# A change to a kernel

A Trainium2 kernel in raw Bass. Each change is traced through the code before it is run; then its result is given, and at the end why.

## The inputs

From the reference program:

~~~python
kernel_name = 'mk_macaron_d2_jaxref_r8_16af80'
~~~

The reference program's inputs, by name, type and shape:

~~~text
L0_attn_x: float32 [4, 1024, 128]
L0_attn_Wqkv: float32 [384, 128]
L0_attn_Wout: float32 [128, 128]
L0_attn_bout: float32 [128]
L0_ffn_router_w: float32 [8, 128]
L0_ffn_expert_bias: float32 [8]
L0_ffn_w1: float32 [8, 256, 128]
L0_ffn_w3: float32 [8, 256, 128]
L0_ffn_w2: float32 [8, 128, 256]
L0_ffn_sw1: float32 [2, 256, 128]
L0_ffn_sw3: float32 [2, 256, 128]
L0_ffn_sw2: float32 [2, 128, 256]
L1_attn_in_proj_weight: float32 [3072, 128]
L1_attn_in_proj_bias: float32 [3072]
L1_attn_out_proj_weight: float32 [128, 1024]
L1_attn_out_proj_bias: float32 [128]
L1_ffn_w_gate: float32 [352, 128]
L1_ffn_w_up: float32 [352, 128]
L1_ffn_w_down: float32 [128, 352]
~~~

## The kernel

This version passes the check below. Parts that the changes do not touch are left out, as marked.

~~~python
import concourse.bass as bass
from concourse import mybir
from contextlib import ExitStack
F32 = mybir.dt.float32
F32R = mybir.dt.float32r
ALU = mybir.AluOpType
ACT = mybir.ActivationFunctionType
AX = mybir.AxisListType
P = 128
D = 128
NT = 32
QT = 4
W = QT * P
NW = NT // QT
# ... lines 15 to 33 left out
                @block.scalar
                def _(act):
                    for sem in self.sems[2::4]:
                        act.sem_clear(sem)
                @block.sync
                def _(sp):
                    for sem in self.sems[3::4]:
                        sp.sem_clear(sem)
        return self.stack.__exit__(*e)
    def sb(self, name, shape, dt=F32):
        return self.stack.enter_context(self.nc.sbuf_tensor(f"{self.name}_{name}", shape, dt))
    def ps(self, name, shape, dt=F32):
        return self.stack.enter_context(self.nc.psum_tensor(f"{self.name}_{name}", shape, dt))
    def sem(self, name):
        self.sems.append(self.stack.enter_context(self.nc.semaphore(f"{self.name}_{name}")))
        return self.sems[-1]
def need(engine, sem, n):
    if not isinstance(n, int) or n > 0:
        engine.wait_ge(sem, n)
def peeled(engine, n, body):
    body(0)
    with engine.Fori(1, n) as k:
        body(k)
def measure(nc, C, t):
    return nc.vector.bn_stats(C["stats"][:, t * 6:t * 6 + 6], C["X"][:, t * D:(t + 1) * D])
def emit_norm_statistics(nc, C, dve, act_sem, rstd_sem, step_sem, steps, mv, std, rstd, tmp, measured=False, meanwhile=None):
    n, stats = steps, C["stats"]
    if not measured:
        for t in range(NT):
            last = measure(nc, C, t)
        last.then_inc(step_sem, 1)
        n += 1
        dve.wait_ge(step_sem, n)
    for k in range(NT):
        last = nc.vector.bn_aggr(mv[:, 2 * k:2 * k + 2], stats[:, 6 * k:6 * k + 6])
    last.then_inc(step_sem, 1)
    n += 1
    dve.wait_ge(step_sem, n)
    mvv = mv[:, :].rearrange("p (t c) -> p t c", c=2)
    nc.vector.tensor_scalar(tmp[:, 0:NT], mvv[:, :, 1], EPS, None, ALU.add).then_inc(rstd_sem, 1)
    if meanwhile:
        meanwhile()
    dve.wait_ge(act_sem, 1)
    nc.vector.reciprocal(rstd[:, :], std[:, :]).then_inc(step_sem, 1)
    n += 1
    dve.wait_ge(step_sem, n)
    nc.vector.tensor_tensor(tmp[:, NT:2 * NT], rstd[:, :], rstd[:, :], ALU.mult).then_inc(step_sem, 1)
    n += 1
    dve.wait_ge(step_sem, n)
    nc.vector.tensor_tensor(tmp[:, NT:2 * NT], tmp[:, NT:2 * NT], tmp[:, 0:NT], ALU.mult).then_inc(step_sem, 1)
    n += 1
    dve.wait_ge(step_sem, n)
    nc.vector.tensor_scalar(tmp[:, NT:2 * NT], tmp[:, NT:2 * NT], -0.5, 1.5, ALU.mult, ALU.add).then_inc(step_sem, 1)
    n += 1
    dve.wait_ge(step_sem, n)
    nc.vector.tensor_tensor(rstd[:, :], rstd[:, :], tmp[:, NT:2 * NT], ALU.mult).then_inc(step_sem, 1)
    n += 1
    dve.wait_ge(step_sem, n)
    return n
class Steps:
    def __init__(self, engine, sem, base=0):
        self.engine, self.sem, self.base, self.n = engine, sem, base, 0
    def count(self, i):
        self.n += 1
        i.then_inc(self.sem, 1)
    def last_done(self):
        self.engine.wait_ge(self.sem, self.base + self.n)
    def done(self, i):
        self.count(i)
        self.last_done()
E_ROUTED, E_SHARED, HID = 8, 2, 256
E_ALL = E_ROUTED + E_SHARED
GU = 2 * HID
HC = HID // P
BIG = 3.0e38
TOKENS = NT * P
SLOT_TILES = 2 * NT + E_ROUTED
FULL_TILES = NT - E_ROUTED + 1
LAST_FIRST_TILE = NT + E_ROUTED - 1
SLOTS = SLOT_TILES * P
# ... lines 114 to 120 stand in the diff
        self.nc, self.d = nc, C["dram"]
        self.wh, self.wl = (s.sb(n, [P, E_ALL * GU], F32R) for n in ("wh", "wl"))
        self.w2 = s.sb("w2", [P, E_ALL * HC * D])
        self.rw, self.rb = s.sb("rw", [P, 32]), s.sb("rb", [P, E_ROUTED])
def keep_busy(nc, C, bank, n):
    for _ in range(n):
        nc.tensor.matmul(bank, C["identb"][:, :], C["after_query"][:, :], start=True, stop=True, skip_group_check=True)
def moe_stage(nc, C, name, Wt, turn, fp4=None):
    X, ident, xh, xl, rank = C["X"], C["ident"], C["xh"], C["xl"], C["rank"]
    wh, wl, w2, d = Wt.wh, Wt.wl, Wt.w2, C["dram"]
    y_dram, xs_dram = C["y_dram"], C["xs_dram"][turn]
    sent1, sent2, y_sent = C["sent1"], C["sent2"], C["y_sent"]
    HALF1 = 16 * (NT // 2) * (turn + 1)
    SENT = 16 * NT * (turn + 1)
    uses = lambda u: len(range(u, QUADS, RING))
    tiles_of = lambda q: min(QT, SLOT_TILES - q * QT)
    held = lambda u: sum(tiles_of(q) for q in range(u, QUADS, RING))
    landed = lambda u, n: 16 * (turn * held(u) + min(QT * n, held(u)))
    NCHUNK = E_SHARED * HC
    ND = NW * NCHUNK
# ... lines 141 to 154 stand in the diff
        left, left_tiles, from_first, to_last = (s.sb(n, [P, 8]) for n in ("left", "left_tiles", "from_first", "to_last"))
        bounds, owner = s.sb("bounds", [1, 3 * E_ROUTED]), s.sb("owner", [1, SLOT_TILES])
        OWNERS_AT, OWN = (12, 13, 14, 16), SLOT_TILES // 4
        own = s.sb("own", [1, SLOT_TILES], mybir.dt.int32)
        dest = s.sb("dest", [P, 2, NT], mybir.dt.int32)
        ones = s.sb("ones", [P, P])
        sg = [s.sb(f"sg{u}", [P, W]) for u in range(2)]
        h = [s.sb(f"h{u}", [P, W]) for u in range(2)]
        hT = [s.sb(f"hT{u}", [P, 2, HC, P]) for u in range(2)]
        xt = sg + h
        yT = s.sb("yT", [P, W])
        score_rows = [yT[:, :], hT[0][:, :, :, :].rearrange("p u c k -> p (u c k)")]
        router_zeroed, scores_kept, scores_turned = s.sem("router_zeroed"), s.sem("scores_kept"), s.sem("scores_turned")
        xq = [s.sb(f"xq{u}", [P, QT, ROW]) for u in range(RING)]
# ... lines 169 to 174 stand in the diff
        AHEAD = 3
        row_bank = lambda w: (tp[0][:, :], tp[1][:, :], gu[0][:, 0, :], gu[0][:, 1, :])[w % (AHEAD + 1)]
        score_bank = lambda half: gu[1][:, half, :]
        turned_scores = (pm, po)
        warm_table = s.sb("warm_table", [P, 1])
        PIECES, HIGH_AT, LOW_AT = 4, (9, 10, 11, 12), (15, 17, 19, 21)
        piece = lambda i: slice(i * E_ROUTED * GU // PIECES, (i + 1) * E_ROUTED * GU // PIECES)
        sgu_loaded = s.sem("sgu_loaded")
        gu_loaded, w2_loaded, router_loaded, tables_loaded, padded = (
            s.sem(x) for x in ("gu_loaded", "w2_loaded", "router_loaded", "tables_loaded", "padded"))
        w_high, w_low = s.sem("w_high"), s.sem("w_low")
        var_ready, std_ready, step = s.sem("var_ready"), s.sem("std_ready"), s.sem("step")
        xn_ready, xt_in_psum, high_ready, low_ready, routed, copied = (
            s.sem(x) for x in ("xn_ready", "xt_in_psum", "high_ready", "low_ready", "routed", "copied"))
        rstep, gap_ready, exp_ready, gates_ready, counted, summed, owners_ready, dest_ready = (
            s.sem(x) for x in ("rstep", "gap_ready", "exp_ready", "gates_ready", "counted", "summed", "owners_ready", "dest_ready"))
        ones_set, tagged, experts_set = s.sem("ones_set"), s.sem("tagged"), s.sem("experts_set")
        gate_ready, up_ready, silu_ready, h_ready, h_used, yT_ready, y_turned, x_updated = (
            s.sem(x) for x in ("gate_ready", "up_ready", "silu_ready", "h_ready", "h_used", "yT_ready", "y_turned", "x_updated"))
        xq_loaded = [s.sem(f"xq_loaded{u}") for u in range(RING)]
        q_turned, q_high, q_low, gu_ready, q_silu, q_h, h_turned, hT_kept, yq_ready, yq_kept = (
            s.sem(x) for x in ("q_turned", "q_high", "q_low", "gu_ready", "q_silu", "q_h", "h_turned", "hT_kept", "yq_ready", "yq_kept"))
        PARTS = 4
        back = [[s.sem(f"back{k}{u}") for u in range(PARTS)] for k in range(2)]
        first_added, added = s.sem("first_added"), s.sem("added")
        LAST_FIRST = LAST_FIRST_TILE // QT
        ADD_FIRST, BACK_AT = PAIRS - NW, LAST_FIRST + RING
        YB = [XN[:, :, :].rearrange("p t c -> p (t c)")[:, 0:NT * D], raw[:, 0:NT * D]]
        wide = lambda t: t[:, :].unsqueeze(2).to_broadcast([P, NT, 8])
        results = [po, tp[1]]
        TURN_AT = (25, 27)
        turned = lambda q: (pm, tp[1], tp[0])[min(q, 2)]
        if fp4:
            NB = (2 * 3 * P + INNER) // BLK
            fw = s.sb("fw", [P, NB * BLK])
            fwb = fw[:, :].rearrange("p (n b) -> p n b", b=BLK)
            fy, fm = (raw[:, u * NB * BLK:(u + 1) * NB * BLK].rearrange("p (n b) -> p n b", b=BLK) for u in range(2))
            fam, fsc, frs = (tot[:, :, :].rearrange("p e t -> p (e t)")[:, i * NB:(i + 1) * NB] for i in range(3))
            f_loaded, f_step, f_turned = s.sem("f_loaded"), s.sem("f_step"), s.sem("f_turned")
            F_FIRST, F_STEPS = 10, 8
        g_of, up_of = (lambda i: gu[0][:, i, :]), (lambda i: gu[1][:, i, :])
        with nc.Block() as block:
            @block.sync
            def _(sp):
                nr = E_ROUTED * GU
                sp.wait_ge(router_zeroed, 1)
                sp.dma_start(Wt.rw[:, 0:E_ROUTED], d["router_w"]).then_inc(router_loaded, 16)
                sp.dma_start(Wt.rb[:, :], d["router_b"].to_broadcast([P, E_ROUTED])).then_inc(router_loaded, 16)
                sp.dma_start(raw[:, nr:], d["sgu"]).then_inc(sgu_loaded, 16)
                sp.dma_start(raw[:, 0:nr], d["gu"]).then_inc(gu_loaded, 16)
                for dst, src in ((before[:, :], "c_before"), (slot_ids[:, :], "c_slot_ids"),
                                 (ids[:, :, :].rearrange("p k t -> p (k t)"), "c_ids"), (restart[:, :], "c_restart")):
                    sp.dma_start(dst, d[src]).then_inc(tables_loaded, 16)
                sp.dma_start(w2[:, E_ROUTED * HC * D:], d["sw2"]).then_inc(w2_loaded, 16)
                sp.dma_start(w2[:, 0:E_ROUTED * HC * D], d["w2"]).then_inc(w2_loaded, 16)
                sp.dma_start(xs_dram, d["c_pad"]).then_inc(padded, 16)
                def load_back(k, parts=range(PARTS)):
                    for part in parts:
                        c = slice(part * NT * D // PARTS, (part + 1) * NT * D // PARTS)
                        sp.dma_start(YB[k][:, c], y_dram[k * TOKENS:(k + 1) * TOKENS, :].rearrange("(p t) c -> p (t c)", p=P)[:, c]).then_inc(back[k][part], 16)
                if fp4:
                    sp.wait_ge(w_low, 1 + PIECES)
                    sp.wait_ge(f_step, 1)
                    for i, n in enumerate(("w_gate", "w_up")):
                        for c, (a, k) in enumerate(IC):
                            o = (3 * i + c) * P
                            sp.dma_start(fw[0:k, o:o + P], d[n][a:a + k, :]).then_inc(f_loaded, 16)
                    sp.dma_start(fw[:, 6 * P:], d["w_down"]).then_inc(f_loaded, 16)
                for half in range(2):
                    sp.wait_ge(sent1[half], HALF1)
                for q in range(QUADS):
                    if q == FULL_TILES // QT:
                        sp.wait_ge(sent2, SENT)
                    if q >= RING:
                        sp.wait_ge(y_sent[q % RING], landed(q % RING, q // RING))
                    if q in (BACK_AT, BACK_AT + 1):
                        if q == BACK_AT:
                            sp.wait_ge(y_sent[LAST_FIRST % RING], landed(LAST_FIRST % RING, LAST_FIRST // RING + 1))
                        load_back(0, range(2 * (q - BACK_AT), 2 * (q - BACK_AT) + 2))
                    rows_of = xs_dram[q * W:q * W + tiles_of(q) * P, :]
                    sp.dma_start(xq[q % RING][:, 0:tiles_of(q), :], rows_of.rearrange("(j p) c -> p j c", p=P)).then_inc(xq_loaded[q % RING], 16)
                for u in range(RING):
                    sp.wait_ge(y_sent[u], landed(u, uses(u)))
                if fp4:
                    sp.wait_ge(f_step, 1 + F_STEPS)
                load_back(1)
            @block.gpsimd
            def _(pool):
                g_ = nc.gpsimd
                I32 = mybir.dt.int32
# ... lines 265 to 270 stand in the diff
                g_.tensor_scalar(to_last[:, :], rank[:, :], 1.0 * P, -1.0 * P, ALU.mult, ALU.add).then_inc(experts_set, 1)
                pool.wait_ge(tables_loaded, 64)
                g_.tensor_copy(XN[:, :, D:D + 1].bitcast(I32), ids[:, 0, :].unsqueeze(2)).then_inc(tagged, 1)
                g_.memset(XN[:, :, D + 1:D + 2], 1.0).then_inc(tagged, 1)
                pool.wait_ge(tagged, 2)
                pool.wait_ge(xn_ready, NT)
                pool.wait_ge(padded, 16)
                pool.wait_ge(dest_ready, 1)
                for half in range(2):
                    send(0, half, sent1[half])
                pool.wait_ge(gates_ready, 2)
                pool.wait_ge(dest_ready, 2)
                for half in range(2):
                    t = slice(half * NT // 2, (half + 1) * NT // 2)
                    pool.wait_ge(sent1[half], HALF1)
                    g_.tensor_copy(XN[:, t, D:D + 1].bitcast(I32), ids[:, 1, t].unsqueeze(2)).then_inc(tagged, 1)
                    g_.tensor_copy(XN[:, t, D + 1:D + 2], g2[:, t].unsqueeze(2)).then_inc(tagged, 1)
                    pool.wait_ge(tagged, 4 + 2 * half)
                    send(1, half, sent2)
                for j in range(SLOT_TILES):
                    q = j // QT
                    pool.wait_ge(yq_kept, j + 1)
                    pool.wait_ge(xq_loaded[q % RING], 16 * (q // RING + 1))
                    g_.indirect_dma_start(y_dram, bass.IndirectOffsetOnAxis(xq[q % RING][:, j % QT, D:D + 1].bitcast(I32), 0),
                                          yq[q % RING][:, j % QT, :], None).then_inc(y_sent[q % RING], 16)
            @block.tensor
            def _(pe):
                mm = nc.tensor.matmul
                def turn_rows(q):
                    pe.wait_ge(xq_loaded[q % RING], 16 * (q // RING + 1))
                    if q == 0:
                        pe.wait_ge(dest_ready, 2)
                    if q == 2:
                        pe.wait_ge(x_updated, NW)
                    if q > 2:
                        pe.wait_ge(q_low, q)
                    for j in range(tiles_of(q)):
                        last = nc.tensor.transpose(turned(q)[:, j * P:(j + 1) * P], xq[q % RING][:, j, 0:D], ident[:, :])
                    last.then_inc(q_turned, 1)
                def gate_up(r, es):
                    q = r // 2
                    pe.wait_ge(q_low, q + 1)
                    if r == 0:
                        pe.wait_ge(silu_ready, ND)
                        pe.wait_ge(w_low, 1 + PIECES)
                    if r == 1:
                        pe.wait_ge(h_ready, ND)
                    need(pe, q_h, r - 1)
                    for u in range(2):
                        c = slice((2 * (r % 2) + u) * P, (2 * (r % 2) + u + 1) * P)
                        for xv, wt, a, b in ((xqh, wh, True, False), (xql, wh, False, False), (xqh, wl, False, True)):
                            last = mm(gu[r % 2][:, u, :], xv[q % 2][:, c], wt[:, bass.ds(es[u] * GU, GU)], start=a, stop=b)
                    last.then_inc(gu_ready, 1)
                def turn_hidden(r):
                    pe.wait_ge(q_h, r + 1)
                    need(pe, hT_kept, r)
                    for u in range(2):
                        for c in range(HC):
                            o = (u * HC + c) * P
                            last = nc.tensor.transpose(pm[:, o:o + P], h[r % 2][:, o:o + P], ident[:, :])
                    last.then_inc(h_turned, 1)
                def down(r, es):
                    pe.wait_ge(hT_kept, r + 1)
                    if r == 0:
                        pe.wait_ge(yT_ready, NW)
                    need(pe, yq_kept, 2 * (r - 1))
                    for u in range(2):
                        o = u * P
                        for c in range(HC):
                            last = mm(results[r % 2][:, o:o + P], hT[r % 2][:, u, c, :], w2[:, bass.ds(es[u] * (HC * D) + c * D, D)], start=(c == 0), stop=(c == HC - 1), skip_group_check=True)
                    last.then_inc(yq_ready, 1)
                def experts(r):
                    return [pe.value_load(own[0:1, 2 * r + u:2 * r + u + 1], min_val=0, max_val=E_ROUTED - 1) for u in range(2)]
                def shared_gate_up(n):
                    w, i = n // NCHUNK, n % NCHUNK
                    e, c = E_ROUTED + i // HC, i % HC
                    o = e * GU + c * P
                    xw = slice(w * W, (w + 1) * W)
                    need(pe, silu_ready, n - 1)
                    for wt, xv, a, b in ((wh, xh, True, False), (wh, xl, False, False), (wl, xh, False, True)):
# ... lines 351 to 356 left out
                def shared_down(n):
# ... lines 358 to 361 left out
                    o = (E_ROUTED * HC + i) * D
# ... lines 363 to 396 left out
                for n in range(ND):
# ... lines 398 to 402 left out
                    if n in (0, COUNT2):
# ... lines 404 to 407 left out
                        cv = (one1, one2)[k][:, :, :].rearrange("p t e -> p (t e)")
                        mm(pm[:, 0:NT * 8], ones[:, :], cv, start=True, stop=True, skip_group_check=True)
                        mm(pm[:, NT * 8:2 * NT * 8], before[:, :], cv, start=True, stop=True, skip_group_check=True).then_inc(summed, 1)
# ... lines 411 to 441 left out
            def _(act):
# ... lines 443 to 446 left out
                for w in range(NW):
# ... lines 448 to 455 left out
                    if w == 3:
                        act.wait_ge(sgu_loaded, 16)
                        c = slice(E_ROUTED * GU, E_ALL * GU)
# ... lines 459 to 469 left out
                def keep(j):
# ... lines 471 to 473 left out
                    if j % QT == 0:
                        need(act, y_sent[q % RING], landed(q % RING, q // RING))
                    a.activation(yq[q % RING][:, j % QT, :], results[r % 2][:, (j % 2) * P:(j % 2 + 1) * P], ACT.Copy,
                                 scale=xq[q % RING][:, j % QT, D + 1:D + 2]).then_inc(yq_kept, 1)
# ... lines 478 to 509 left out
            def _(dve):
# ... lines 511 to 520 left out
                def rest(w):
# ... lines 522 to 537 left out
                for w in range(NW):
                    rest(w)
                    if w + AHEAD < NW:
                        normalise(w + AHEAD)
                    if w == 5:
                        low_weights(slice(E_ROUTED * GU, E_ALL * GU), 1)
# ... lines 544 to 555 left out
                def largest(src, m, one, k):
                    st.done(v.tensor_reduce(m[:, :], src[:, :, :], AX.X, ALU.max))
                    st.done(v.tensor_tensor(eq[:, :, :], src[:, :, :], wide(m), ALU.is_equal))
                    st.done(v.tensor_tensor(eq[:, :, :], eq[:, :, :], rankv, ALU.mult))
                    st.done(v.tensor_reduce(r1[:, :], eq[:, :, :], AX.X, ALU.max))
                    v.tensor_tensor(one[:, :, :], eq[:, :, :], wide(r1), ALU.is_equal).then_inc(counted, 1)
                    dve.wait_ge(counted, k + 1)
                def order(k, hidden_at):
                    dve.wait_ge(summed, k + 1)
                    st.done(v.tensor_copy(tot[:, :, :], pm[:, 0:NT * 8].rearrange("p (t e) -> p e t", e=8)))
                    st.done(v.tensor_tensor_scan(incl[:, :], restart[:, :], tot[:, :, :].rearrange("p e t -> p (e t)"), 0.0, ALU.mult, ALU.add))
                    iv = incl[:, :].rearrange("p (e t) -> p e t", e=8)
                    st.count(v.tensor_tensor(pos[:, :, :], iv, tot[:, :, :], ALU.subtract))
# ... lines 569 to 585 left out
                    st.done(v.tensor_tensor(pos[:, :, :], pos[:, :, :], pm[:, NT * 8:2 * NT * 8].rearrange("p (t e) -> p e t", e=8), ALU.add))
                    st.done(v.tensor_tensor(tot[:, :, :], pos[:, :, :], each(limit), ALU.is_ge))
                    st.count(v.tensor_tensor(pos[:, :, :], pos[:, :, :], each(base), ALU.add))
                    st.done(v.tensor_tensor(tot[:, :, :], tot[:, :, :], each(step_up), ALU.mult))
                    st.done(v.tensor_tensor(pos[:, :, :], pos[:, :, :], tot[:, :, :], ALU.add))
                def position(one, p, k):
                    st.done(v.tensor_tensor(one[:, :, :], one[:, :, :], pos[:, :, :].rearrange("p e t -> p t e"), ALU.mult))
                    st.done(v.tensor_reduce(p[:, :], one[:, :, :], AX.X, ALU.add))
                    v.tensor_scalar(dest[:, k, :], p[:, :], 0.0, None, ALU.add).then_inc(dest_ready, 1)
                def make_room():
                    iv = incl[:, :].rearrange("p (e t) -> p e t", e=8)
# ... lines 597 to 600 left out
                def make_bounds():
                    e = lambda i: bounds[0:1, i * E_ROUTED:(i + 1) * E_ROUTED]
                    st.count(v.tensor_copy(e(0), cum[0][0:1, :]))
                    st.count(v.tensor_scalar(e(1), from_first[0:1, :], cum[0][0:1, 7:8], float(P), ALU.add, ALU.add))
                    st.done(v.tensor_scalar(e(2), cum[1][0:1, :], cum[0][0:1, 7:8], float(P * E_ROUTED), ALU.add, ALU.add))
                def owners(part):
                    c = slice(part * OWN, (part + 1) * OWN)
                    below = yq[part][0:1, :, :].rearrange("p j c -> p (j c)")[:, 0:OWN * 3 * E_ROUTED].rearrange("p (j e) -> p j e", e=3 * E_ROUTED)
                    st.done(v.tensor_tensor(below, bounds[:, :].unsqueeze(1).to_broadcast([1, OWN, 3 * E_ROUTED]),
                                            slot_ids[:, c].unsqueeze(2).to_broadcast([1, OWN, 3 * E_ROUTED]), ALU.is_le))
                    st.done(v.tensor_reduce(owner[:, c], below, AX.X, ALU.add))
                    if part == 3:
                        st.done(v.tensor_copy(own[:, :], owner[:, :]))
                        v.tensor_scalar(own[:, :], own[:, :], E_ROUTED - 1, None, ALU.bitwise_and).then_inc(owners_ready, 1)
                for half in range(2):
                    dve.wait_ge(scores_turned, half + 1)
                    st.done(v.tensor_tensor(L[:, half * NT // 2:(half + 1) * NT // 2, :].rearrange("p (g j) e -> p g j e", g=QT),
                                            turned_scores[half][:, :].rearrange("p (j g e) -> p g j e", j=QT, g=QT)[:, :, :, 0:E_ROUTED],
                                            Wt.rb[:, :].unsqueeze(1).unsqueeze(1).to_broadcast([P, QT, QT, E_ROUTED]), ALU.add))
                largest(L, m1, one1, 0)
                shared_hidden(0)
                st.done(v.tensor_scalar(L2[:, :, :], one1[:, :, :], -BIG, None, ALU.mult))
                st.done(v.tensor_tensor(L2[:, :, :], L2[:, :, :], L[:, :, :], ALU.add))
# ... lines 624 to 626 left out
                position(one1, p1, 0)
                make_room()
                shared_hidden(4)
                largest(L2, m2, one2, 1)
# ... lines 631 to 636 left out
                position(one2, p2, 1)
# ... lines 638 to 735 left out
NU = CH1 * NW
# ... lines 737 to 740 left out
def tail_stage(nc, C, name, Wt, out):
    X, ident, mask16, stats, d = C["X"], C["ident"], C["mask16"], C["stats"], C["dram"]
    wguT, wdT = Wt.wguT, Wt.wdT
    AHEAD = 12
# ... lines 745 to 762 left out
    L_S, L_TURN, L_PV, L_OUT = 1, 11, 12, 14
    spare = lambda T: T < AHEAD - 1 or T >= AHEAD + NU + L_PV
    HIGH_AT, LOW_AT = {1: 0, 3: 1, 4: 2}, {4: (0, 1), 5: (2, 3), 6: (4, 5), 7: (6, 7), 8: (8,), 9: (9,)}
    U = mybir.dt.uint32
    with Scope(nc, name) as s:
# ... lines 768 to 800 left out
        def gate_bank(n, j, c):
            return p4 if c and spare(2 * n + 2 + j) else gup
        def turn_bank(n, j):
            return p5 if j and spare(2 * n + 7) else tf
        with nc.Block() as block:
# ... lines 806 to 1219 left out
            def _(pool):
                g_ = nc.gpsimd
                st = Steps(pool, nroot)
                def inverse_root(k):
# ... lines 1224 to 1226 left out
                    st.count(g_.tensor_scalar(var[:, t], var[:, t], -0.5, None, ALU.mult))
                    st.done(g_.tensor_scalar(root[:, t], root[:, t], ROOT_SCALE, None, ALU.mult))
                    for turn in range(3):
                        st.done(g_.tensor_tensor(sq[:, t], root[:, t], root[:, t], ALU.mult))
                        st.done(g_.tensor_tensor(sq[:, t], sq[:, t], var[:, t], ALU.mult))
                        st.done(g_.tensor_scalar(sq[:, t], sq[:, t], 1.5, None, ALU.add))
                        op = g_.tensor_tensor((rstd if turn == 2 else root)[:, t], sq[:, t], root[:, t], ALU.mult)
                        if turn < 2 or centred:
                            st.done(op)
                    if centred:
                        st.done(g_.tensor_tensor(sq[:, t], means[:, t, 0], rstd[:, t], ALU.mult))
                        op = g_.tensor_scalar(shift[:, t], sq[:, t], -1.0, None, ALU.mult)
                    op.then_inc(scaled, 1)
                def negate(n):
                    u, c = n % 2, slice(0 if n - 2 in PAIR else HB, HB + XB if n in PAIR else HB)
                    pool.wait_ge(qstep, QSTEPS * (quantised(n) - 1) + 2)
                    g_.tensor_scalar(neg[u][:, c], sc[u][:, c], -1.0, None, ALU.mult).then_inc(neg_ready, 1)
                def scale_back(n):
# ... lines 1245 to 1247 left out
                    if n in PAIR:
                        need(pool, x_turned, NTH[n])
                        g_.tensor_tensor(q[:, HB:, :], y[u][:, HB:, :], over_block(neg[u][:, HB:]), ALU.mult).then_inc(xq_ready, 1)
                    if n - 2 in PAIR:
                        need(pool, h_turned, 2 * NTH[n - 2])
                        g_.tensor_tensor(q[:, 0:HB, :], y[u][:, 0:HB, :], over_block(neg[u][:, 0:HB]), ALU.mult).then_inc(hq_ready, 1)
                def low_weights(r):
# ... lines 1255 to 1259 left out
                    g_.tensor_tensor(piece(wl), piece(raw), piece(wh).bitcast(F32), ALU.subtract).then_inc(wl_ready, 1)
                def add_bias(w):
# ... lines 1262 to 1264 left out
                    g_.tensor_tensor(xs, xs, bo[:, :].unsqueeze(1).to_broadcast([P, QT, D]), ALU.add).then_inc(biased, 1)
                def expand(j):
# ... lines 1267 to 1270 left out
                    g_.tensor_tensor(pm[j % 2][:, :, :, :], Pn[:, h0:h0 + 8, :].unsqueeze(3).to_broadcast([P, 8, SEQ1, PER]),
                                     mask16[:, :].unsqueeze(1).unsqueeze(1).to_broadcast([P, 8, SEQ1, PER]), ALU.mult).then_inc(expanded, 1)
                for T in TICKS:
                    n, i, even = T // 2, T - AHEAD, T % 2 == 0
                    some = n in PAIR or n - 2 in PAIR
                    if T == 2:
                        pool.wait_ge(small_loaded, 64)
                        g_.tensor_copy(bvw[:, :, :], bv[:, :].unsqueeze(2).to_broadcast([P, CH1, P])).then_inc(spread, 1)
# ... lines 1279 to 1300 left out
def attention0_stage(nc, C, name, Wt):
# ... lines 1302 to 1305 left out
    with Scope(nc, name) as s:
# ... lines 1307 to 1310 left out
        RING = 3
        Q = [s.sb(f"Q{u}", [P, SEQ0], F32R) for u in range(2)]
        QK = [s.sb(f"QK{u}", [P, SEQ0], F32R) for u in range(RING)]
# ... lines 1314 to 1356 left out
        USES, MAXIMUM, EXPONENTIAL = [], 0, 1
# ... lines 1358 to 1376 left out
        with nc.Block() as block:
            @block.sync
            def _(sp):
                sp.dma_start(raw, d["qkv_w"]).then_inc(loaded, 16)
                sp.dma_start(bo, d["bout"].to_broadcast([P, D])).then_inc(bo_loaded, 16)
                def spread_keys(G, c, done):
                    for h in range(4):
                        r = slice(32 * h, 32 * h + 32)
                        sp.dma_start(KM[G % 2][r, h % 2, c].bitcast(F32), QK[G % RING][r, c].bitcast(F32)).then_inc(done, 16)
# ... lines 1386 to 1423 left out
            def _(pe):
# ... lines 1425 to 1446 left out
                def buffer_free(kind, G, n):
# ... lines 1448 to 1453 left out
                    if u >= 3:
                        before, g, k = USES[u - 3]
                        need(pe, *((maxed, NM * g + k + 1) if before == MAXIMUM else (exp_done, NE * g + k + 1)))
# ... lines 1457 to 1484 left out
                def exp_unit(G, e):
# ... lines 1486 to 1490 left out
                    for pair in range(2):
                        r = slice(64 * pair, 64 * pair + 64)
                        last = mm(b[:, 2 * pair:2 * pair + 2, 0:width * P], QK[G % RING][r, kt * P:(kt + 1) * P],
# ... lines 1494 to 1684 left out
            def _(dve):
                v = nc.vector
                def split(G, i, k):
                    need(dve, high_done, 4 * G + k + 1)
                    dst = Q[G % 2] if i // 2 else QK[G % RING]
                    if i // 2:
                        need(dve, st_ready, NE * (G - 2) + (NE0 if i % 2 else 0) + 1 if G >= 2 else 0)
                    else:
                        need(dve, st_ready, NE * (G - RING + 1))
# ... lines 1694 to 1787 left out
            def _(pool):
                g_ = nc.gpsimd
                def select(G, j, c):
                    need(pool, exp_done, NE * G + FIRST_OF[j] + 1)
                    blk = Pr[j % 4][:, :, c * P:(c + 1) * P]
                    g_.affine_select(blk, blk, [[0, 4], [1, P]], ALU.is_ge, 0.0, base=0, channel_multiplier=-1).then_inc(selected, 1)
                g_.memset(KM[0][:, 0, :].bitcast(F32), 0.0).then_inc(zeroed, 1)
                pool.wait_ge(xn_ready, NT)
                g_.memset(parts[:, :, :, :], -BIG).then_inc(ready, 1)
                g_.memset(V[:, :, :, DH0:DH0 + 1], 1.0).then_inc(ones_set, 1)
                g_.memset(mw[:, :, :, :].bitcast(F32), 0.0).then_inc(ready, 1)
                for buf in (QM[0], KM[1], QM[1]):
                    g_.memset(buf[:, :, :].bitcast(F32), 0.0).then_inc(zeroed, 1)
# ... lines 1801 to 1803 left out
                g_.tensor_tensor(xt, xt, bo.unsqueeze(1).to_broadcast([P, NT, D]), ALU.add).then_inc(biased, 1)
# ... lines 1805 to 1809 left out
def build(nc, d, out):
    with Scope(nc, "k") as s:
        BF16 = mybir.dt.bfloat16
        X = s.sb("X", [P, NT * D])
        C = dict(X=X, stats=s.sb("stats", [P, NT * 6]), ident=s.sb("ident", [P, P]), rank=s.sb("rank", [P, E_ROUTED]),
# ... lines 1815 to 1819 left out
        C["y_sent"] = [s.sem(f"y_sent{u}") for u in range(RING)]
# ... lines 1821 to 1857 left out
def kernel(**inputs):
# ... lines 1859 to 1874 left out
    after = np.where(p[None] > p[:, None], NEG, 0.0).astype(np.float32)
# ... lines 1876 to 1880 left out
    arrays = {
# ... lines 1882 to 1891 left out
        "c_rank": c(np.broadcast_to(np.arange(E_ROUTED, 0, -1, dtype=np.float32), (P, E_ROUTED))),
        "c_after_query": after, "c_rows": c(rows), "c_headmask": c((p[:, None] // 32 == np.arange(4)[None]).astype(np.float32)), "c_mask16": mask16,
        "c_before": (p[:, None] < p[None]).astype(np.float32), "c_slot_ids": (P * np.arange(SLOT_TILES, dtype=np.float32)).reshape(1, -1),
        "c_ids": c((p[:, None, None] * NT + t[None, None] + TOKENS * np.arange(2)[None, :, None]).reshape(P, -1).astype(np.float32)),
        "c_restart": c(np.broadcast_to((np.arange(E_ROUTED * NT) % NT > 0).astype(np.float32), (P, E_ROUTED * NT))), "c_pad": pad,
# ... lines 1897 to 1904 left out
~~~

## The check

Each version is built for the chip and then run in the instruction-level simulator with its race detector on. The run must end, and the outputs must be finite and agree with the reference within bounds. A version can fail by a data race, a semaphore race, a deadlock, NaN or inf, wrong values, a read of memory that it has not written, or a refusal by the build. The simulator fills memory that was never written with NaN and refuses most reads of bytes that still belong to an earlier tile.

## Change 1, to the kernel above

~~~diff
--- before.py
+++ after.py
@@ -114,7 +114,7 @@
 ROW = D + 2
 QUADS = -(-SLOT_TILES // QT)
 PAIRS = SLOT_TILES // 2
-RING = 6
+RING = 8
 ROUND = 2.0 ** 23
 class MoeWeights:
     def __init__(self, nc, C, s):
@@ -141,14 +141,13 @@
     COUNT2, GATES_AT = 6, 6
     with Scope(nc, name) as s:
         XN = s.sb("XN", [P, NT, ROW])
-        before, slot_ids = s.sb("before", [P, P]), s.sb("slot_ids", [1, SLOT_TILES])
-        ids, restart = s.sb("ids", [P, 2, NT]), s.sb("restart", [P, E_ROUTED * NT])
+        rest, rested = s.sb("rest", [P, NT]), s.sem("rested")
+        slot_ids = s.sb("slot_ids", [1, SLOT_TILES])
+        ids = s.sb("ids", [P, 2, NT])
         raw = s.sb("raw", [P, E_ALL * GU])
         mv = s.sb("mv", [P, NT * 2])
         std, rstd, tmp = s.sb("std", [P, NT]), s.sb("rstd", [P, NT]), s.sb("tmp", [P, 2 * NT])
-        L, eq, L2 = s.sb("L", [P, NT, 8]), s.sb("eq", [P, NT, 8]), s.sb("L2", [P, NT, 8])
-        one1, one2 = s.sb("one1", [P, NT, 8]), s.sb("one2", [P, NT, 8])
-        tot, incl, pos = s.sb("tot", [P, 8, NT]), s.sb("incl", [P, 8 * NT]), s.sb("pos", [P, 8, NT])
+        tot = s.sb("tot", [P, 8, NT])
         m1, m2, r1, dif, ex, den, g1, g2, p1, p2 = (s.sb(n, [P, NT]) for n in ("m1", "m2", "r1", "dif", "ex", "den", "g1", "g2", "p1", "p2"))
         tiles, base, limit, step_up = (s.sb(n, [P, 8]) for n in ("tiles", "base", "limit", "step_up"))
         cum = [s.sb(f"cum{u}", [P, 8]) for u in range(2)]
@@ -169,6 +168,10 @@
         xqh = [s.sb(f"xqh{u}", [P, W], F32R) for u in range(2)]
         xql = [s.sb(f"xql{u}", [P, W], F32R) for u in range(2)]
         yq = [s.sb(f"yq{u}", [P, QT, D]) for u in range(RING)]
+        spare = lambda i: yq[i // 2][:, 2 * (i % 2):2 * (i % 2) + 2, :].rearrange("p j c -> p (j c)")
+        by_tile, by_expert = (lambda i: spare(i).rearrange("p (t e) -> p t e", e=8)), (lambda i: spare(i).rearrange("p (e t) -> p e t", e=8))
+        L, eq, L2, one1, one2 = (by_tile(i) for i in range(8, 13))
+        incl, pos, restart, before = spare(13), by_expert(14), spare(7), spare(15)[:, 0:P]
         gu = [s.ps(f"gu{u}", [P, 2, 512]) for u in range(2)]
         tp = [s.ps(f"tp{u}", [P, 512]) for u in range(2)]
         pm, po = s.ps("pm", [P, 512]), s.ps("po", [P, 512])
@@ -265,6 +268,8 @@
                 def send(k, half, sent):
                     for t in range(half * NT // 2, (half + 1) * NT // 2):
                         g_.indirect_dma_start(xs_dram, bass.IndirectOffsetOnAxis(dest[:, k, t:t + 1], 0), XN[:, t, :], None).then_inc(sent, 16)
+                        g_.tensor_copy(rest[:, :], ids[:, 0, :]).then_inc(rested, 1)
+                        pool.wait_ge(rested, k * NT + t + 1)
                 g_.memset(Wt.rw[:, :], 0.0).then_inc(router_zeroed, 1)
                 g_.memset(ones[:, :], 1.0).then_inc(ones_set, 1)
                 g_.tensor_scalar(from_first[:, :], rank[:, :], -1.0 * P, 1.0 * P * E_ROUTED, ALU.mult, ALU.add).then_inc(experts_set, 1)
~~~

### Trace

1. The diff, hunk by hunk.
 - Hunk 1: `RING` goes from 6 to 8. This resizes the lists `xq`, `yq`, `xq_loaded` and `C["y_sent"]`, and feeds `uses`, `held`, `landed` and `BACK_AT`.
 - Hunk 2: the separate tensors `before`, `restart`, `L`, `eq`, `L2`, `one1`, `one2`, `incl` and `pos` go; `rest` [P, 32] and semaphore `rested` arrive.
 - Hunk 3: those nine names become views into `yq[3]` to `yq[7]`.
 - Hunk 4: `send` gains a `tensor_copy` into `rest` and a wait on `rested` after each indirect DMA.

2. Constants. `SLOT_TILES = 2 * NT + E_ROUTED` = 72, `QUADS` = 18 (q runs 0..17), `PAIRS` = 36, `LAST_FIRST_TILE` = 39, `LAST_FIRST` = 39 // 4 = 9. `FULL_TILES` = 25, so the `sent2` wait stands at q = 6.

3. Space. Two more `xq` cost 2 × 4 × 130 × 4 = 4160 bytes per partition, two more `yq` cost 2 × 4 × 128 × 4 = 4096, and `rest` costs 128: 8384 in all. Removed are 512 (`before`), 1024 (`restart`) and 7 × 1024 for the other seven: 8704. The kernel shrinks by 320 bytes. Added semaphores are two `y_sent`, two `xq_loaded` and one `rested` per stage; the total in use cannot be formed from the printed lines.

4. Shapes of the views. `spare(i)` takes two 128-wide rows of `yq[i // 2]`, contiguous, 256 floats. `by_tile` gives [P, 32, 8] and `by_expert` [P, 8, 32]. `incl[:, :]` and `restart[:, :]` are [P, 256], and `before` is [P, 128]. All match their old uses, including `pos[:, :, :].rearrange("p e t -> p t e")`. The indices 7 to 15 are distinct, so no two views overlap.

5. Does `owners` overwrite a live view? It writes `yq[part][0:1]`, floats 0..431 (18 × 24), for part 0..3. Part 3 reaches floats 256..431 of `yq[3]`, which is `restart` on partition 0. `restart` is read by the scan in `order`, and that scan is closed by `st.done`. `owners` needs `bounds`, which `make_bounds` builds from `cum[1]`, the second ordering's result. So the last scan is complete on the same engine, with a semaphore wait behind it. No clash.

6. Can ScalarE's `keep` write `yq[4]` to `yq[7]` while the views are live? In turn 0 `landed(u, 0)` is 0, so `need` gives no wait. The data path orders it instead: `turn_rows(0)` waits `pe.wait_ge(dest_ready, 2)`, which `position(one2, p2, 1)` raises after its reads of `one2` and `pos`. `L`, `eq` and `L2` are consumed earlier on VectorE, through `st.done` and `counted`. TensorE's read of `before` is followed by `summed`, on which `order` waits. Thus the rows that reach `yq` come after the views' last printed reads. The gating lines for `own` are left out.

7. The table loads. `sp.dma_start(dst, d[src])` now fills `yq[7]` and `yq[3]`; `tables_loaded` is still 4 × 16 = 64. The readers' waits are partly in omitted lines, and their names are unchanged.

8. The `send` addition. For k = 0, t = 0 the copy raises `rested` to 1 and the wait is 0 × 32 + 0 + 1 = 1. At t = 15 it is 16; half 1 runs 17 to 32; k = 1 starts at 33 and ends at 64. The sequence is exact. `ids` is int32-or-float in SBUF and `rest` is SBUF, so GpSimd may touch both. The inner `def rest(w)` is local to the VectorE function and does not disturb the name that the GpSimd closure sees.

9. The ring waits. `uses(0)` = 3 (0, 8, 16), `uses(1)` = 3 (1, 9, 17), the others 2. At q = 8 the wait is `landed(0, 1)` = 16 × min(4, 12) = 64, the four tiles of quad 0. At q = 17 it is `landed(1, 2)` = 128, quads 1 and 9. GpSimd raises `y_sent[q % RING]` 16 per tile, so each count is reachable. Quads 0..7 load without a `y_sent` wait, yet q = 6 still waits for `sent2`. The ring itself holds.

10. `BACK_AT`. The line is `ADD_FIRST, BACK_AT = PAIRS - NW, LAST_FIRST + RING`. With the old ring it was 9 + 6 = 15, and the test `if q in (BACK_AT, BACK_AT + 1):` fired at q = 15 and 16, both inside 0..17. Now it is 9 + 8 = 17, so the pair is (17, 18).

11. Do both trips still happen? At q = 17, `load_back(0, range(2 * (q - BACK_AT), 2 * (q - BACK_AT) + 2))` gives range(0, 2): parts 0 and 1 raise `back[0][0]` and `back[0][1]`. The second half, range(2, 4), needs q = 18, and `for q in range(QUADS)` stops at 17. After the loop only `load_back(1)` is issued, which raises `back[1][...]`. No printed line issues parts 2 and 3 of k = 0.

12. Who needs them? `YB[0]` is the view over `XN` that receives each token's first expert result, in four parts with one semaphore each. `back[0][2]` and `back[0][3]` never leave 0. The VectorE add is in omitted lines, but `first_added`, `ADD_FIRST` and the four-part semaphores exist to consume every part before adding it into `X`. A wait for 16 on `back[0][2]` can never be met; VectorE stops there and the block does not end. Were there no such wait, half of `X` would receive stale `XN`, giving wrong values; a DMA-fed read without its wait would be implausible in the passing kernel.

13. Could something fail earlier? The build arithmetic is valid Python, with no index past a list: `back[k][part]` uses 0 and 1 only, and `yq[7]` exists. The printed orders in steps 5 to 9 show no race before the tail of the first MoE stage.

14. Weighing. The missing load of parts 2 and 3 is certain on every schedule and arises in turn 0. The aliasing, the riskiest-looking part, is ordered by `dest_ready`, `st.done` and `summed`. The forecast is that the first MoE stage hangs with VectorE waiting on `back[0][2]`; wrong values is the lesser alternative.

Verdict before the run: it deadlocks (chance of passing: 3 in 100).

### Result

The version deadlocked.

~~~text
DeadlockException: Deadlock detected!
simulate(): machine quiescent with 11 timeline(s) still parked — deadlock:
  Core 0: DVE is stuck at I-5421 (TensorScalarPtr, kernel.py:701): m1_back02 (Sem176) is 0 and must be >= 16. Nothing found on this core adds to it under that name.
  Core 0: SP is stuck at I-199 (EventSemaphore, just after kernel.py:258): k_y_sent0 (Sem103) is 160 and must be >= 192. PL I-884 (DMACopy, kernel.py:299) would add 16, but comes 2 instructions after I-881, where PL is stuck; 13 more instructions would add to it.
  Core 0: PL is stuck at I-881 (EventSemaphore, just before kernel.py:299): m1_yq_kept (Sem173) is 66 and must be >= 67. ACT I-4774 (Activation, kernel.py:481) would add 1, but ACT is stuck at it; 5 more instructions would add to it.
  Core 0: ACT is stuck at I-4774 (Activation, kernel.py:481): m1_yq_ready (Sem172) is 33 and must be >= 34. PE I-4232 (Matmult, kernel.py:345) would add 1, but comes 8 instructions after I-4204, where PE is stuck; 2 more instructions would add to it.
  C
~~~

## Trying a fix

Steps 10 and 11 found it: `BACK_AT` is 17, so q = 18 never comes, and DVE holds at `m1_back02`, 0 against 16. PE, ACT (33 against 34), PL (66 against 67) and SP (160 against 192) likely queue behind it. Both trips must fit within q 0..17.

~~~diff
--- before.py
+++ after.py
@@ -202,5 +202,5 @@
         first_added, added = s.sem("first_added"), s.sem("added")
         LAST_FIRST = LAST_FIRST_TILE // QT
-        ADD_FIRST, BACK_AT = PAIRS - NW, LAST_FIRST + RING
+        ADD_FIRST, BACK_AT = PAIRS - NW, LAST_FIRST + RING - 1
         YB = [XN[:, :, :].rearrange("p t c -> p (t c)")[:, 0:NT * D], raw[:, 0:NT * D]]
         wide = lambda t: t[:, :].unsqueeze(2).to_broadcast([P, NT, 8])
~~~

The trips move to q = 16 and 17, so all four parts load. By q = 16 the ring waits cover quads 0 to 8, and the explicit wait on `y_sent[1]` for 128 covers quad 9, so every first-expert row has landed. No wait needs a quad above 9, so no new cycle appears. Space and semaphores are unchanged. The remaining risk is a fault in omitted lines or the later stage that the deadlock hid. Chance of passing: 85 in 100.

The patched version passed the check.

The patched version passed the check; it was not run on a chip. The patch cures the fault: all four parts of `back[0]` are issued behind quads 0 to 9. Quad 16's `xq` load now waits for quad 9 too.

"Both trips must fit within q 0..17" is too strict: `load_back(1)` stands after the loop. "No wait needs a quad above 9" holds for SP's waits inside the loop; its waits after the loop need quads up to 17. By the index sum alone, `RING = 9` would put the second trip at q = 18 again, outside the loop's range.

## Why change 1 failed

The deciding rule is code arithmetic: a wait needs an increment that the program issues. A Python loop drops a trip outside its range without an error, so the build did not object. Before the change, the smaller `RING` left one trip to spare; no printed line ties `BACK_AT + 1` to `QUADS`. The increments are absent from the instruction stream itself, so a chip would stop at the same wait (not run).

The trace in hindsight. The forecast was right, and step 11 decided it from the sum in step 10. Step 12 inferred VectorE's wait from left-out lines, and the message confirms it.

One clause of step 13 is false: `back[k][part]` does not use "0 and 1 only", since `load_back(1)` takes the default `parts=range(PARTS)` and indexes `back[1]` from 0 to 3. The list has four entries, so its conclusion stands. The recounted figures hold: 8384 bytes added against 8704 removed, `landed(0, 1)` = 64, `landed(1, 2)` = 128, and `rested` ending at 64. The wait at which SP stands, the first of those after its loop, is `landed(0, 3)` with turn 0, 16 × min(12, 12) = 192, which fits `uses(0)` = 3.

Step 7 and the end of step 6 left readers' waits on unprinted lines. The patched version keeps the aliased views, so its pass settles those for the simulator alone.

To carry over. When a constant such as a ring depth changes, recompute every loop index derived from it, such as `LAST_FIRST + RING`, and check that each trip that issues a DMA and its semaphore increment still falls inside the loop's range or is issued outside the loop.
